# A change to a kernel

A Trainium2 kernel in Tile. Each change is traced through the code before it is run; then its result is given, and at the end why.

## The inputs

From the reference program:

~~~python
kernel_name = 'mk_sandwich_d1_jaxref_r8_143cb6'
~~~

The reference program's inputs, by name, type and shape:

~~~text
L0_attn_u: float32 [4, 1024, 256]
L0_attn_in_proj_kernel: float32 [256, 1288]
L0_attn_conv1d_weight: float32 [768, 4]
L0_attn_conv1d_bias: float32 [768]
L0_attn_dt_bias: float32 [8]
L0_attn_A_log: float32 [8]
L0_attn_D: float32 [8]
L0_attn_norm_weight: float32 [512]
L0_attn_out_proj_kernel: float32 [512, 256]
L0_ffn_gate_W_packed: int32 [2048, 128]
L0_ffn_gate_scales: float32 [2048, 8]
L0_ffn_up_W_packed: int32 [2048, 128]
L0_ffn_up_scales: float32 [2048, 8]
L0_ffn_down_W_packed: int32 [256, 1024]
L0_ffn_down_scales: float32 [256, 64]
~~~

## The kernel

This version passes the check below. Parts that the changes do not touch are left out, as marked.

~~~python
import math
from contextlib import ExitStack
import concourse.bass as bass
import concourse.tile as tile
from concourse import mybir
from concourse._compat import with_exitstack
F32 = mybir.dt.float32
I32 = mybir.dt.int32
U8 = mybir.dt.uint8
F8 = mybir.dt.float8e4
AF = mybir.ActivationFunctionType
ALU = mybir.AluOpType
PSUM = bass.MemoryType.PSUM
P = 128
EPS = 1e-5
NB, L, DM = 4, 1024, 256
DI, NH, HD, DS = 512, 8, 64, 128
DPROJ = 2 * DI + 2 * DS + NH
NF = (DI + 2 * DS) // P
SEGS = [(0, 0, 256), (0, 256, 256)] + [(b, 0, 512) for b in range(1, NB)] + \
    [(b, 512, 512) for b in range(NB)]
TMAX = 512
CMAX = TMAX // P
HALF = TMAX // 2
EARLY = 60000.0
FRONT = 2 + 1 + NF
MASKED = -1.0e30
MLP = 2048
NN = MLP // P
C0, C1 = 0.7978845608028654, 0.044715
class View:
    def __init__(self, buf, chain=()):
        self.buf, self.chain = buf, chain
    def __getitem__(self, at):
        return View(self.buf, self.chain + (lambda a: a[at],))
    def rearrange(self, *p, **k):
        return View(self.buf, self.chain + (lambda a: a.rearrange(*p, **k),))
    def bitcast(self, *p):
        return View(self.buf, self.chain + (lambda a: a.bitcast(*p),))
    def unsqueeze(self, *p):
        return View(self.buf, self.chain + (lambda a: a.unsqueeze(*p),))
    def to_broadcast(self, *p):
        return View(self.buf, self.chain + (lambda a: a.to_broadcast(*p),))
    def partition_broadcast(self, *p):
        return View(self.buf, self.chain + (lambda a: a.partition_broadcast(*p),))
    def on(self, slot):
        a = slot
        for f in self.chain:
            a = f(a)
        return a
class Buffer:
    def __init__(self, pool, kind):
        self.pool, self.slot, self.left, self.product = pool, None, 0, None
        self.kind = kind
        self.touched = []
class Pool:
    def __init__(self, slots, ahead=1):
        self.slots, self.ahead = slots, ahead
        self.free = [(0.0, k) for k in range(len(slots))]
        self.waiting, self.full = [], set()
    def get(self, kind=None):
        b = Buffer(self, kind)
        self.waiting.append(b)
        return View(b)
    def may_start(self, b):
        if b.slot is not None:
            return 0.0
        if not self.free:
            return None
        at = 0
        while at < self.ahead and at < len(self.waiting) and self.waiting[at] is not b:
            at += 1
        if at >= self.ahead or at >= len(self.waiting) or (at > 0 and len(self.free) < 2):
            return None
        return min(self.free)[0]
    def take(self, b):
        when, b.slot = min(self.free)
        assert b.kind != "seeded" or b.slot in self.full
        (self.full.add if b.kind else self.full.discard)(b.slot)
        self.free.remove((when, b.slot))
        self.waiting.remove(b)
class Step:
    pass
SLACK = {"SP": 1500.0, **{(e, "PE"): 600.0 for e in ("DVE", "ACT", "POOL")},
# ... lines 85 to 103 left out
class Recorder:
    ENGINES = {"tensor": "PE", "vector": "DVE", "scalar": "ACT", "gpsimd": "POOL", "sync": "SP"}
    def __init__(self, nc):
        self.nc, self.steps, self.key, self.floor = nc, [], None, 0.0
    def __getattr__(self, engine):
        if engine not in self.ENGINES:
            raise AttributeError(engine)
        return Queue(self, engine)
    def add(self, engine, name, args, kwargs):
        st = Step()
        st.engine, st.name, st.args, st.kwargs = engine, name, args, kwargs
        st.at, st.key, st.floor = len(self.steps), self.key, self.floor
        outs, ins = [], []
# ... lines 117 to 119 left out
        for k, a in kwargs.items():
            if isinstance(a, View):
                (outs if k in ("out", "accum_out") else ins).append(a)
        if name == "matmul" and not kwargs.get("start", True):
            ins.append(outs[0])
        before = {}
        st.buffers = []
        for write, views in ((False, ins), (True, outs)):
            for v in views:
                b = v.buf
                if b not in st.buffers:
                    st.buffers.append(b)
                a = v.on(b.pool.slots[0])
                for lo, hi in spans(a):
                    for lo2, hi2, w2, s2 in b.touched:
                        if s2 is not st and lo < hi2 and lo2 < hi and (write or w2):
                            flows = w2 and not write
                            before[s2] = before.get(s2, False) or flows
                        elif a.space == bass.MemoryType.PSUM and s2.engine != engine:
                            before.setdefault(s2, False)
        for write, views in ((False, ins), (True, outs)):
            for v in views:
                for lo, hi in spans(v.on(v.buf.pool.slots[0])):
                    if write:
                        v.buf.touched = [t for t in v.buf.touched
                                         if not (lo <= t[0] and t[1] <= hi and t[3] is not st)]
                    v.buf.touched.append((lo, hi, write, st))
        if engine == "PE":
            if outs[0].buf.product is not None:
                before.setdefault(outs[0].buf.product, False)
            outs[0].buf.product = st
        for b in st.buffers:
            b.left += 1
        st.before = before
        st.shapes = [tuple(v.on(v.buf.pool.slots[0]).shape) for v in outs + ins]
        st.pointers = sum(isinstance(kwargs.get(k), View) for k in ("bias", "scale"))
        st.space = [v.on(v.buf.pool.slots[0]).space for v in ins]
        st.bytes = 4
        for d in st.shapes[0]:
            st.bytes *= d
        st.n = max([1] + [self.width(s) for s in st.shapes])
        st.busy, st.after = self.weigh(st)
        self.steps.append(st)
        return st
    @staticmethod
    def width(shape):
        n = 1
        for d in shape[1:]:
            n *= d
        return n
    @staticmethod
    def weigh(st):
        e, n = st.engine, st.n
        if e == "PE":
            cols = Recorder.width(st.shapes[0])
            if st.name == "transpose":
                return max(109.0, cols * 0.42), 220.0
            return 2 * max(109.0, cols * 0.837), 220.0
        if e == "DVE":
            if st.name == "bn_stats":
                return 60 + n * 1.05, 130.0
            if st.name == "tensor_scalar" and bass.MemoryType.PSUM not in st.space:
                return 70 + n * 0.53, 130.0
            return 65 + n * 1.05 + (0 if st.name == "tensor_tensor" else 20), 130.0
        if e == "ACT":
            if st.name == "dma_start":
                return 500.0, 0.0
            acc = 93 if "accum_out" in st.kwargs else 0
            return 110 + n * 0.72 + 75 * st.pointers + acc, 160.0
        if e == "POOL":
            if ALU.pow in st.args:
                return 523.0, 70.0
            if st.name == "affine_select":
                return 40 + n * 1.0, 70.0
            return (250 if n < 40 else 60 + n * 1.9), 70.0
        return 60.0, 0.0
    def issue(self, tc, rank, patience):
        steps = self.steps
        follows = [[] for _ in steps]
        for st in steps:
            st.missing = len(st.before)
            st.ready = st.floor
            st.rank = rank(st)
            for b in st.before:
                follows[b.at].append(st)
        open_ = {e: [] for e in self.ENGINES.values()}
        for st in steps:
            if not st.missing:
                open_[st.engine].append(st)
        free = {e: 0.0 for e in open_}
        wires = {}
        order = []
        while len(order) < len(steps):
            best = None
            for e, sts in open_.items():
                when = {}
                for st in sts:
                    starts = [b.pool.may_start(b) for b in st.buffers]
                    if None not in starts:
                        when[st] = max(starts + [st.ready, free[e]])
                if when:
                    first = min(when.values()) + patience(e, min(when.values()))
                    pick = min((st for st in when if when[st] <= first),
                               key=lambda st: (st.rank, st.at))
                    if best is None or when[pick] < best[0]:
                        best = when[pick], pick
            assert best is not None, "the buffers do not suffice"
            t, st = best
            e = st.engine
            st.start = t
            free[e] = t + st.busy
            st.end = free[e] + st.after
            if st.name == "dma_start":
                begin = max(free[e], wires.get(e, 0.0))
                wires[e] = begin + st.bytes / 250.0
                st.end = wires[e] + 1900.0
            for b in st.buffers:
                if b.slot is None:
                    b.pool.take(b)
                b.left -= 1
                b.until = max(getattr(b, "until", 0.0), st.end)
                if not b.left:
                    b.pool.free.append((b.until, b.slot))
            open_[e].remove(st)
            order.append(st)
            for f in follows[st.at]:
                flows = f.before[st]
                if e == "PE" and f.engine == "PE":
                    r = st.start
                elif f.engine != e:
                    r = st.end + SLACK.get(e, SLACK.get((e, f.engine), 0.0))
                elif flows:
                    r = st.end
                else:
                    r = st.start
                f.ready = max(f.ready, r)
                f.missing -= 1
                if not f.missing:
                    open_[f.engine].append(f)
        self.order = order
        with tc.manual_schedule():
            for st in order:
                real = lambda a: a.on(a.buf.pool.slots[a.buf.slot]) if isinstance(a, View) else a
                getattr(getattr(self.nc, st.queue), st.name)(
                    *[real(a) for a in st.args], **{k: real(a) for k, a in st.kwargs.items()})
class Queue:
    def __init__(self, rec, queue):
        self.rec, self.queue = rec, queue
    def __getattr__(self, name):
        def call(*args, **kwargs):
            st = self.rec.add(Recorder.ENGINES[self.queue], name, args, kwargs)
            st.queue = self.queue
            return st
        return call
def rank(st):
    kind, s = st.key
    if kind == "ffn":
        return 25 + 10 * s if st.engine == "PE" else 5
    if kind == "down":
        return 27 + 10 * s
    return {"load": 0, "small": 11, "mix": 10 + 10 * s if s < 2 else 10 * s - 10, "w": 14 + 10 * s, "z": 13}[kind]
@with_exitstack
def mamba_ffn_kernel(
    ctx: ExitStack,
    tc: tile.TileContext,
    u: bass.AP,
    w_in: bass.AP,
    conv_w: bass.AP,
    conv_b: bass.AP,
    dt_bias: bass.AP,
    a_log: bass.AP,
    d_skip: bass.AP,
    norm_w: bass.AP,
    w_out: bass.AP,
    g_pack: bass.AP,
    g_scale: bass.AP,
    u_pack: bass.AP,
    u_scale: bass.AP,
    d_pack: bass.AP,
    d_scale: bass.AP,
    out: bass.AP,
):
    r = Recorder(tc.nc)
    sb = ctx.enter_context(tc.tile_pool(name="sb", bufs=1))
    psum = ctx.enter_context(tc.tile_pool(name="psum", bufs=1, space=PSUM))
    hbm = ctx.enter_context(tc.tile_pool(name="hbm", bufs=1, space=bass.MemoryType.DRAM))
    def pool(name, shape, k=1, ahead=2, of=None, dtype=F32):
        of = of or sb
        return Pool([of.tile(shape, dtype, name=f"{name}{j}") for j in range(k)], ahead)
    def fixed(name, shape):
        return pool(name, shape).get()
    def given(ap):
        return Pool([ap]).get()
    u, w_in, conv_w, conv_b, dt_bias, a_log, d_skip, norm_w, w_out = map(
        given, (u, w_in, conv_w, conv_b, dt_bias, a_log, d_skip, norm_w, w_out))
    g_pack, g_scale, u_pack, u_scale, d_pack, d_scale, out = map(
        given, (g_pack, g_scale, u_pack, u_scale, d_pack, d_scale, out))
    banks_a = pool("a", [P, 512], 2, 3, psum)
    banks_f = pool("f", [P, 512], 4, 2, psum)
    banks_d = pool("d", [P, 512], 2, 2, psum)
    pools = {
        "x": pool("x", [P, CMAX, DM], 3), "xnT": pool("xnT", [P, 2, TMAX]),
        "xc": pool("xc", [P, NF, TMAX]), "xn": pool("xn", [P, DM], 2, 3), "th": pool("th", [P, TMAX], 3, 3),
        "sz": pool("sz", [P, DI], 3), "e": pool("e", [P, NH, P], 2), "xt": pool("xt", [P, DI], 2),
        "bt": pool("bt", [P, DS], 2), "xdt": pool("xdt", [P, NH, HD], 2),
        "xw": pool("xw", [P, NH, HD], 2), "y": pool("y", [P, NH, HD], 3),
        "yo": pool("yo", [P, NH, HD]), "yT": pool("yT", [P, DI], 2), "xf": pool("xf", [P, 2, P], 2),
        "xfT": pool("xfT", [P, 2, TMAX], 2), "act": pool("act", [P, HALF], 3, 3),
        "fo": pool("fo", [P, DM], 2), "cst": pool("cst", [CMAX * NH, P], 2),
        "rows": pool("rows", [CMAX * NH, P], 2, of=hbm), "dec": pool("dec", [P, 3 * CMAX * NH], 2),
        "edge": pool("edge", [P, NF, 3], 2), "part": pool("part", [P, NF, 3], 2),
        **{k + who: pool(k + who, shape, 4, 4) for who in "mf"
           for k, shape in (("mv", [P, CMAX, 2]), ("st", [P, 6]), ("rs", [P, CMAX]))},
        "one": pool("one", [P, 1], 24, 8),
        **{k: pool(k, [P, CMAX * NH], 2)
           for k in ("dtv", "dte", "dtz", "dtz2", "dt", "da", "ncs", "dtd")},
    }
    def get(tag):
        return pools[tag].get()
    def rows_of(s):
        b, t0, T = SEGS[s]
        return b * L + t0, T
    shared = {}
    def by_segment(s, tag, cut):
        if s > 1:
            return cut(get(tag), slice(0, SEGS[s][2]))
        if tag not in shared:
            shared[tag] = get(tag)
        return cut(shared[tag], slice(SEGS[s][1], SEGS[s][1] + SEGS[s][2]))
    xs = {}
    def load_x(s):
        r0, T = rows_of(s)
        x = by_segment(s, "x", lambda t, c: t[:, c.start // P : c.stop // P, :])
        r.floor = (0.0, 12000.0, 30000.0)[min(s, 2)]
        r.sync.dma_start(out=x, in_=u[r0 : r0 + T, :].rearrange("(i p) d -> p i d", p=P))
        r.floor = 0.0
        xs[s] = x
    win = fixed("win", [P, 2, DPROJ])
    def load_win(c0, c1, queue=r.sync):
        queue.dma_start(out=win[:, :, c0:c1],
                         in_=w_in[:, c0:c1].rearrange("(k p) m -> p k m", p=P))
    r.key = ("load", 0)
    load_x(0)
    load_win(2 * DI, DPROJ)
    load_win(DI, 2 * DI)
    small_loads = {}
    for name, shape, src in (("dtb", [P, NH], dt_bias), ("aneg", [P, NH], a_log),
                             ("cw", [P, NF, 4], conv_w), ("cb", [P, NF], conv_b),
                             ("dsk", [P, NH], d_skip), ("nw", [P, DI // P], norm_w)):
        t = small_loads[name] = fixed(name, shape)
        if name == "cw":
            src = src.rearrange("p (f k) -> p f k", k=4)
        elif name in ("dtb", "aneg", "dsk"):
            src = src[0].partition_broadcast(P)
        r.scalar.dma_start(out=t, in_=src)
    dtb, aneg, cw, cb, dsk, nw = [small_loads[k] for k in ("dtb", "aneg", "cw", "cb", "dsk", "nw")]
    ident = fixed("ident", [P, P])
    r.gpsimd.memset(ident, 0.0)
    r.gpsimd.affine_select(out=ident, in_=ident, compare_op=ALU.not_equal, fill=1.0, base=0,
                           pattern=[[-1, P]], channel_multiplier=1)
    mhalf = fixed("mhalf", [P, CMAX])
    r.gpsimd.memset(mhalf, -0.5)
    upper = fixed("upper", [P, P])
    r.gpsimd.memset(upper, 1.0)
    r.gpsimd.affine_select(out=upper, in_=upper, compare_op=ALU.is_ge, fill=0.0,
                           base=0, pattern=[[1, P]], channel_multiplier=-1)
    lower = fixed("lower", [P, P])
    r.gpsimd.memset(lower, 1.0)
    r.gpsimd.affine_select(out=lower, in_=lower, compare_op=ALU.is_gt, fill=0.0,
                           base=0, pattern=[[-1, P]], channel_multiplier=1)
    ones = fixed("ones", [P, P])
    r.gpsimd.memset(ones, 1.0)
    wo = fixed("wo", [P, DI // P, DM])
    wide = fixed("wide", [P, 4 * MLP])
    wg, wu = [wide[:, j * 2 * MLP : (j + 1) * 2 * MLP].rearrange("p (k n) -> p k n", k=2)
              for j in range(2)]
    nblk = 2 * 7 * HALF
    blocks = [wide[:, j * nblk : (j + 1) * nblk].rearrange("p (m b c) -> p m b c", m=2, b=7)
              for j in range(2)]
    xsum = wide[:, 2 * nblk : 2 * nblk + 4 * HALF].rearrange("p (k c) -> p k c", k=4)
    sums = fixed("sums", [P, 4, HALF])
    stock = pool("stock", [NN // 4, P, 2, 7, HALF], of=hbm).get()
    wd = fixed("wd", [P, 2, MLP])
    state = [fixed(f"state{b}", [P, DI]) for b in range(NB)]
    tails = [fixed(f"tail{b}", [P, NF, 3]) for b in range(NB)]
    big = [fixed(f"big{j}", [P, 2 * MLP]) for j in range(2)]
    def over_heads(v, n):
        return v.unsqueeze(2).to_broadcast([P, NH, n])
    def little(tag, n):
        return get(tag)[:, :n]
    def rstd_of(var, n, factor=1.0):
        v = get("rsm")[:, :n]
        r.gpsimd.tensor_scalar(v, var, factor, EPS * factor, ALU.mult, ALU.add)
        r.gpsimd.tensor_tensor(v, v, mhalf[:, :n], ALU.pow)
        return v
    def stats_of(rows, who="m"):
        n = len(rows)
        mv = get("mv" + who)[:, :n, :]
        for i, row in enumerate(rows):
            st = get("st" + who)
            r.vector.bn_stats(st, row)
            r.vector.bn_aggr(mv[:, i, :], st)
        return mv
    def prepare_small():
        r.scalar.activation(aneg, aneg, AF.Exp)
        r.vector.tensor_scalar_mul(aneg, aneg, -1.0)
        r.vector.tensor_scalar_mul(cw, cw, 0.5)
        r.vector.tensor_scalar_mul(cb, cb, 0.5)
    def prepare_z():
        load_win(0, DI, r.scalar)
        for kk in range(2):
            r.scalar.activation(win[:, kk, 0:DI], win[:, kk, 0:DI], AF.Copy, scale=0.5)
    def prepare_wo():
        r.scalar.dma_start(out=wo, in_=w_out.rearrange("(c p) m -> p c m", p=P))
        n = DI // P
        mean = fixed("mean", [P, n])
        for c in range(n):
            r.scalar.activation(wo[:, c, :], wo[:, c, :], AF.Identity, scale=nw[:, c : c + 1],
                                accum_out=mean[:, c : c + 1])
        r.gpsimd.tensor_scalar(mean, mean, 1.0 / DM, 0.0, ALU.mult, ALU.add)
        for c in range(n):
            r.gpsimd.tensor_tensor(wo[:, c, :], wo[:, c, :],
                                   mean[:, c : c + 1].to_broadcast([P, DM]), ALU.subtract)
    def unpack(pack, scale, room, dst, queues, own, spare=None):
        w, sc = room[:, :MLP].bitcast(I32), room[:, MLP:]
        queues[0].dma_start(out=w, in_=pack)
        queues[1].dma_start(out=sc, in_=scale.unsqueeze(1).to_broadcast([8, 16, MLP]))
        if spare is None:
            by, lo, hi = [get("th") for _ in range(3)]
        else:
            by, lo, hi = [spare[:, k * 512 : (k + 1) * 512] for k in range(3)]
        sg = get("yo").rearrange("p h c -> p (h c)").bitcast(I32)
        r.scalar.copy(by.bitcast(U8), w.bitcast(U8).rearrange("p (n k) -> p n k", k=4)[:, :, 0])
        by, lo, hi = by.bitcast(I32), lo.bitcast(I32), hi.bitcast(I32)
        r.vector.tensor_scalar(lo, by, 0x07070707, 2, ALU.bitwise_and, ALU.logical_shift_left)
        r.vector.tensor_scalar(sg, by, 4, 0x80808080 - (1 << 32),
                               ALU.logical_shift_left, ALU.bitwise_and)
        r.vector.tensor_tensor(lo, lo, sg, ALU.bitwise_or)
        r.vector.tensor_scalar(hi, by, 2, 0x1C1C1C1C, ALU.logical_shift_right, ALU.bitwise_and)
        r.vector.tensor_scalar(sg, by, 0x80808080 - (1 << 32), None, ALU.bitwise_and)
        r.vector.tensor_tensor(hi, hi, sg, ALU.bitwise_or)
        for q in range(4):
            cols = slice(q * 512, (q + 1) * 512)
            for par, codes in enumerate((lo, hi)):
                (r.vector if q < own else r.gpsimd).tensor_tensor(
                    dst[:, par, cols], codes.bitcast(F8)[:, cols], sc[:, cols], ALU.mult)
    def weight_sums():
        for m, w in enumerate((wg, wu)):
            for b, (kk, c0) in enumerate(((0, 0), (1, 0), (1, MLP // 2))):
                r.sync.dma_start(
                    out=stock[:, :, m, b, :].rearrange("k p c -> p k c"),
                    in_=w[:, kk, c0 : c0 + MLP // 2].rearrange("p (k c) -> p k c", c=HALF))
            for k in range(NN // 4):
                lo = slice(k * HALF, (k + 1) * HALF)
                hi = slice(MLP // 2 + k * HALF, MLP // 2 + (k + 1) * HALF)
                a11, a12, a21, a22 = w[:, 0, lo], w[:, 1, lo], w[:, 0, hi], w[:, 1, hi]
                t = sums
                r.gpsimd.tensor_tensor(t[:, 0, :], a21, a22, ALU.add)
                r.gpsimd.tensor_tensor(t[:, 1, :], t[:, 0, :], a11, ALU.subtract)
                r.gpsimd.tensor_tensor(t[:, 2, :], a11, a21, ALU.subtract)
                r.gpsimd.tensor_tensor(t[:, 3, :], a12, t[:, 1, :], ALU.subtract)
                r.sync.dma_start(out=stock[k, :, m, 3:7, :], in_=t)
    xfT = {}
    def mixer(s):
        b, t0, T = SEGS[s]
        NC = T // P
        W = NC * NH
        v_ = {}
        def ps_a():
            v_["n"] = v_.get("n", 0) + 1
            if s == 0:
                return banks_f.get()
            return (banks_d if s == 1 and v_["n"] % 2 else banks_a).get()
        def norm_in():
            x = v_["x"] = xs[s]
# ... lines 495 to 507 left out
        def step_sizes():
            xnT = v_["xnT"]
            pdt = ps_a()
            for i in range(NC):
                for kk in range(2):
                    r.tensor.matmul(pdt[:, i * NH : (i + 1) * NH],
                                     lhsT=xnT[:, kk, i * P : (i + 1) * P],
                                     rhs=win[:, kk, DPROJ - NH : DPROJ],
                                     start=(kk == 0), stop=(kk == 1))
            v = little("dtv", W)
            r.vector.tensor_tensor(v.rearrange("p (i h) -> p i h", h=NH),
                                    pdt[:, :W].rearrange("p (i h) -> p i h", h=NH),
                                    dtb.unsqueeze(1).to_broadcast([P, NC, NH]), ALU.add)
            e = little("dte", W)
            r.vector.scalar_tensor_tensor(e, v, -1.0, v, ALU.mult, ALU.max)
            r.scalar.activation(e, e, AF.Exp, scale=-1.0)
            z = little("dtz", W)
            r.vector.tensor_scalar(z, e, 2.0, None, ALU.add)
            r.vector.reciprocal(z, z)
            r.vector.tensor_tensor(z, z, e, ALU.mult)
            z2 = little("dtz2", W)
            r.vector.tensor_tensor(z2, z, z, ALU.mult)
            r.vector.tensor_scalar(e, z2, 1.0 / 17.0, None, ALU.mult)
            for k in (15, 13, 11, 9, 7, 5, 3):
                r.vector.scalar_tensor_tensor(e, e, 1.0 / k, z2, ALU.add, ALU.mult)
            r.vector.scalar_tensor_tensor(e, e, 1.0, z, ALU.add, ALU.mult)
            r.vector.tensor_scalar(e, e, 2.0, None, ALU.mult)
            dt = v_["dt"] = little("dt", W)
            r.vector.scalar_tensor_tensor(dt, v, 0.0, e, ALU.max, ALU.add)
            da = v_["da"] = little("da", W)
            r.vector.tensor_tensor(da.rearrange("p (i h) -> p i h", h=NH),
                                    dt.rearrange("p (i h) -> p i h", h=NH),
                                    aneg.unsqueeze(1).to_broadcast([P, NC, NH]), ALU.mult)
        def decays():
            dt, da = v_["dt"], v_["da"]
            pct = ps_a()
            r.tensor.matmul(pct[:W, :P], lhsT=da, rhs=upper, start=True, stop=True)
            cst = get("cst")[:W, :]
            r.scalar.copy(cst, pct[:W, :P])
            rows = v_["rows"] = get("rows")[:W, :]
            r.sync.dma_start(out=rows, in_=cst)
            pcs = ps_a()
            for j, m in enumerate((upper, lower, ones)):
                r.tensor.matmul(pcs[:, j * W : (j + 1) * W], lhsT=m, rhs=da,
                                 start=True, stop=True)
            dec = get("dec")[:, : 3 * W]
            r.scalar.activation(dec, pcs[:, : 3 * W], AF.Exp)
            dec = v_["dec"] = dec.rearrange("p (a w) -> p a w", a=3)
            ncs = v_["ncs"] = little("ncs", W)
            r.vector.tensor_scalar(ncs, pcs[:, :W], -1.0, None, ALU.mult)
            dtd = v_["dtd"] = little("dtd", W)
            r.vector.tensor_tensor(dtd, dt, dec[:, 1, :], ALU.mult)
        def carried():
# ... lines 561 to 566 left out
            for k in range(3):
                n = 3 - k
                to = part if k else edge
                r.gpsimd.tensor_tensor(to[:, :, :n], tail[:, :, k:],
                                        cw[:, :, k : k + 1].to_broadcast([P, NF, n]), ALU.mult)
                if k:
                    r.gpsimd.tensor_tensor(edge[:, :, :n], edge[:, :, :n], part[:, :, :n],
                                            ALU.add)
        def features(f):
            xnT, xc = v_["xnT"], v_["xc"]
            pp = ps_a()
            for kk in range(2):
                r.tensor.matmul(pp[:, :T], lhsT=win[:, kk, DI + f * P : DI + (f + 1) * P],
                                 rhs=xnT[:, kk, :], start=(kk == 0), stop=(kk == 1))
            h = xc[:, f, :]
            r.scalar.activation(h, pp[:, :T], AF.Identity, scale=cw[:, f, 3:4],
                                 bias=cb[:, f : f + 1])
            if t0 + T < L:
                r.scalar.copy(tails[b][:, f, :], pp[:, T - 3 : T])
            if t0 > 0:
                r.vector.tensor_tensor(h[:, 0:3], h[:, 0:3], v_["edge"][:, f, :], ALU.add)
# ... lines 588 to 591 left out
            th = get("th")[:, :T]
            r.scalar.activation(th, h, AF.Tanh)
            r.vector.scalar_tensor_tensor(h, th, 1.0, h, ALU.add, ALU.mult)
        def inner(i):
            if i == 0 and s + 1 < len(SEGS) and s + 1 not in xs:
                load_x(s + 1)
            xnT, xc = v_["xnT"], v_["xc"]
            tok = slice(i * P, (i + 1) * P)
            hs = slice(i * NH, (i + 1) * NH)
            last = t0 + T == L and i == NC - 1
            n = f"{s}_{i}"
            e_ = v_["e", i] = get("e")
            r.sync.dma_start(out=e_, in_=v_["rows"][hs, :].partition_broadcast(P))
            r.gpsimd.affine_select(out=e_, in_=e_, compare_op=ALU.is_ge, fill=MASKED, base=0,
                                    pattern=[[0, NH], [1, P]], channel_multiplier=-1)
            for h in range(NH):
                j = i * NH + h
                r.scalar.activation(e_[:, h, :], e_[:, h, :], AF.Exp,
                                     bias=v_["ncs"][:, j : j + 1])
            px = ps_a()
            for f in range(4):
                r.tensor.transpose(px[:, f * P : (f + 1) * P], xc[:, f, tok], ident)
            xt = get("xt")
            r.scalar.copy(xt, px)
            xt = xt.rearrange("p (h c) -> p h c", c=HD)
            xdt = v_["xdt", i] = get("xdt")
            r.vector.tensor_tensor(xdt, xt, over_heads(v_["dt"][:, hs], HD), ALU.mult)
            if not last:
                xw = v_["xw", i] = get("xw")
                r.vector.tensor_tensor(xw, xt, over_heads(v_["dtd"][:, hs], HD), ALU.mult)
            y = v_["y", i] = get("y")
            r.gpsimd.tensor_tensor(y, xt, over_heads(dsk, HD), ALU.mult)
            pgb = ps_a()
            r.tensor.matmul(pgb[:, :P], lhsT=xc[:, 4, tok], rhs=xc[:, 5, tok],
                             start=True, stop=True)
            r.tensor.transpose(pgb[:, P : 2 * P], xc[:, 4, tok], ident)
            bt = v_["bt", i] = get("bt")
            r.scalar.copy(bt, pgb[:, P : 2 * P])
            r.vector.tensor_tensor(e_, e_, pgb[:, :P].unsqueeze(1).to_broadcast([P, NH, P]),
                                    ALU.mult)
        def gate(i):
            xnT = v_["xnT"]
            tok = slice(i * P, (i + 1) * P)
            pz = ps_a()
            for kk in range(2):
                r.tensor.matmul(pz, lhsT=xnT[:, kk, tok], rhs=win[:, kk, 0:DI],
                                 start=(kk == 0), stop=(kk == 1))
            sz = v_["sz", i] = get("sz")
            r.scalar.activation(sz, pz, AF.Tanh)
            r.vector.scalar_tensor_tensor(sz, sz, 1.0, pz, ALU.add, ALU.mult)
# ... lines 642 to 672 left out
        def gated(i):
            n = f"{s}_{i}"
            yf = v_["y", i].rearrange("p h c -> p (h c)")
            sz = v_["sz", i]
            r.vector.tensor_tensor(yf, yf, sz, ALU.mult)
            ssq = v_["ssq", i] = get("one")
            r.scalar.activation(sz, yf, AF.Square, accum_out=ssq)
            pyT = ps_a()
            for c in range(4):
                r.tensor.transpose(pyT[:, c * P : (c + 1) * P], yf[:, c * P : (c + 1) * P], ident)
            yT = v_["yT", i] = get("yT")
            r.scalar.copy(yT, pyT)
# ... lines 685 to 706 left out
        def turned(i):
            if i == 0:
                xfT[s] = by_segment(s, "xfT", lambda t, c: t[:, :, c])
            pfT = ps_a()
            for kk in range(2):
                r.tensor.transpose(pfT[:, kk * P : (kk + 1) * P], v_["xf", i][:, kk, :], ident)
            r.scalar.copy(xfT[s][:, :, i * P : (i + 1) * P],
                           pfT[:, : 2 * P].rearrange("p (k t) -> p k t", k=2))
# ... lines 715 to 729 left out
    def gelu(a, g):
        r.scalar.activation(a, g, AF.Square, scale=math.sqrt(C1))
        r.vector.scalar_tensor_tensor(a, a, 1.0, g, ALU.add, ALU.mult)
        r.scalar.activation(a, a, AF.Tanh, scale=C0)
        r.vector.scalar_tensor_tensor(a, a, 1.0, g, ALU.add, ALU.mult)
    def ffn(s):
        b, t0, T = SEGS[s]
        r0, _ = rows_of(s)
        NC = T // P
# ... lines 739 to 745 left out
        v_ = {}
        def widen(n):
            cols = slice(n * P, (n + 1) * P)
            bank = banks_f.get("full")
            for m, w in enumerate((wg, wu)):
                for kk in range(2):
                    r.tensor.matmul(bank[:, m * T : (m + 1) * T], lhsT=w[:, kk, cols],
                                    rhs=xfT[s][:, kk, :], start=(m == 0 and kk == 0),
                                    stop=(kk == 1), skip_group_check=True)
            a = get("act")
            gelu(a, bank[:, :T])
            r.vector.tensor_tensor(at[:, n, :], a, bank[:, T : 2 * T], ALU.mult)
        def fetch(k):
            r.sync.dma_start(out=blocks[k % 2], in_=stock[k])
        def token_sums():
            x = xfT[s]
            t = v_["sums"] = xsum
            b11, b12 = x[:, 0, :HALF], x[:, 0, HALF:]
            b21, b22 = x[:, 1, :HALF], x[:, 1, HALF:]
            r.vector.tensor_tensor(t[:, 0, :], b12, b11, ALU.subtract)
            r.vector.tensor_tensor(t[:, 1, :], b22, t[:, 0, :], ALU.subtract)
            r.vector.tensor_tensor(t[:, 2, :], b22, b12, ALU.subtract)
            r.vector.tensor_tensor(t[:, 3, :], b21, t[:, 1, :], ALU.subtract)
            v_["raw"] = b11, b21, b22
        def product(m, j, out, blk, x, start=False):
            r.tensor.matmul(out, lhsT=blocks[j // 2 % 2][:, m, blk, j % 2 * P : j % 2 * P + P],
                            rhs=x, start=start, stop=True, skip_group_check=True)
        def seven(m, j, c22=None):
            b11, b21, b22 = v_["raw"]
            t1, t2, t3, t4 = [v_["sums"][:, k, :] for k in range(4)]
# ... lines 776 to 791 left out
        def widen_pair(j):
            g = big[1][:, j % 2 * 2 * TMAX : (j % 2 + 1) * 2 * TMAX]
            a = big[1][:, (j % 2 + 2) * 2 * TMAX : (j % 2 + 3) * 2 * TMAX]
            one, two = seven(0, j, g[:, HALF : 2 * HALF])
            r.scalar.copy(g[:, :HALF], one[:, :HALF])
            r.scalar.copy(g[:, TMAX:], two)
            gelu(a, g)
            one, two = seven(1, j)
            r.vector.tensor_tensor(at[j % 4][:, :TMAX], a[:, :TMAX], one, ALU.mult)
            r.vector.tensor_tensor(at[j % 4][:, TMAX:], a[:, TMAX:], two, ALU.mult)
        def narrow(tiles):
            r.key = ("down", s)
            if not tiles[0]:
                v_["pd"] = [banks_d.get() for i in range(0, NC, 2)]
            for i in range(NC):
                pd = v_["pd"][i // 2][:, i % 2 * DM : (i % 2 + 1) * DM]
                for n in tiles:
                    tt, par = divmod(n, 2)
                    r.tensor.matmul(pd, lhsT=inter[n][i], rhs=wd[:, par, tt * DM : (tt + 1) * DM],
                                    start=(n == 0 and i % 2 == 0), stop=(n == NN - 1),
                                    skip_group_check=True)
            r.key = ("ffn", s)
        def finish(i):
            x = xs[s]
            pd = v_["pd"][i // 2][:, i % 2 * DM : (i % 2 + 1) * DM]
            om = stats_of([pd], "f")
            q = get("rsf")[:, 0:1]
            r.gpsimd.tensor_scalar(q, om[:, 0, 1:2], 1.0, EPS * 2.0 ** -10, ALU.mult, ALU.add)
            r.gpsimd.tensor_tensor(q, q, mhalf[:, 0:1], ALU.pow)
            o = get("fo")
            r.vector.tensor_scalar(o, pd, om[:, 0, 0:1], q, ALU.subtract, ALU.mult)
            r.gpsimd.tensor_tensor(o, o, x[:, i, :], ALU.add)
            r.sync.dma_start(out=out[r0 + i * P : r0 + (i + 1) * P, :], in_=o)
        if s < 2:
            steps = [lambda n=n: widen(n) for n in range(NN)]
            steps += [lambda n=n: narrow((n,)) for n in range(NN)]
        else:
            steps = [token_sums]
            for j in range(NN // 2):
                if j % 2 == 0:
                    steps.append(lambda k=j // 2: fetch(k))
                steps.append(lambda j=j: widen_pair(j))
                steps.append(lambda j=j: narrow((j, j + 8)))
        return steps + [lambda i=i: finish(i) for i in range(NC)]
    r.key = ("small", 0)
    prepare_small()
    ns = len(SEGS)
    mix = [mixer(s) for s in range(ns)]
    def do(kind, s, steps):
        for step in steps:
            r.key = (kind, s)
            step()
    do("mix", 0, mix[0][:FRONT])
    r.key = ("w", 0)
    r.floor = 3000.0
    unpack(u_pack, u_scale, big[1], wu, (r.sync, r.scalar), 0, wd[:, 1, :])
    r.key = ("z", 0)
    prepare_z()
    r.key = ("w", 0)
    unpack(g_pack, g_scale, big[0], wg, (r.scalar, r.scalar), 2, wd[:, 0, :])
    r.key = ("z", 0)
    prepare_wo()
    load_x(1)
    do("mix", 0, mix[0][FRONT:])
    do("mix", 1, mix[1][:FRONT])
    do("mix", 1, mix[1][FRONT:])
    for s in range(ns):
        steps = ffn(s)
        if s == 0:
            do("ffn", 0, steps[:4])
            r.key, r.floor = ("w", 1), 22000.0
            unpack(d_pack, d_scale, big[1], wd, (r.sync, r.sync), 0)
            r.floor = 0.0
            steps = steps[4:]
        do("ffn", s, steps)
        if s == 0:
            r.key = ("w", 2)
            weight_sums()
        if s + 2 < ns:
            do("mix", s + 2, mix[s + 2])
    r.issue(tc, rank, lambda e, at: 150.0 if at < EARLY else 30.0)
def kernel(**inputs):
    import numpy as np
    import concourse.bacc as bacc
    from concourse.bass_utils import run_bass_kernel_spmd
    g = {k: np.asarray(v) for k, v in inputs.items()}
    def by_feature(a):
        k = a.reshape(a.shape[0] // P, P, -1)
        return k.transpose(1, 0, 2).reshape(P, -1)
    def by_row(a):
        return a.reshape(MLP // 256, P, 2, -1).transpose(3, 0, 2, 1).reshape(-1, MLP)
    def by_tile(a):
        return a.reshape(8, -1, DM).transpose(1, 0, 2).reshape(-1, MLP)
    ins = [
        ("u", g["L0_attn_u"].reshape(NB * L, DM)),
        ("w_in", g["L0_attn_in_proj_kernel"]),
# ... lines 888 to 893 left out
        ("w_out", g["L0_attn_out_proj_kernel"]),
        ("g_pack", by_row(g["L0_ffn_gate_W_packed"])),
        ("g_scale", by_row(g["L0_ffn_gate_scales"])),
        ("u_pack", by_row(g["L0_ffn_up_W_packed"])),
        ("u_scale", by_row(g["L0_ffn_up_scales"])),
        ("d_pack", by_tile(g["L0_ffn_down_W_packed"].T)),
        ("d_scale", by_tile(g["L0_ffn_down_scales"].T)),
    ]
    nc = bacc.Bacc("TRN2", target_bir_lowering=False, num_devices=1)
    arrays, args = {}, []
    for name, a in ins:
        a = np.ascontiguousarray(a)
        arrays[f"in_{name}_dram"] = a
        args.append(nc.dram_tensor(f"in_{name}_dram", a.shape, mybir.dt.from_np(a.dtype),
                                   kind="ExternalInput").ap())
    args.append(nc.dram_tensor("out_dram", (NB * L, DM), F32, kind="ExternalOutput").ap())
# ... lines 910 to 914 left out
~~~

## The check

Each version is built for the chip and then run in the instruction-level simulator with its race detector on. The run must end, and the outputs must be finite and agree with the reference within bounds. A version can fail by a data race, a semaphore race, a deadlock, NaN or inf, wrong values, a read of memory that it has not written, or a refusal by the build. The simulator fills memory that was never written with NaN and refuses most reads of bytes that still belong to an earlier tile. Tile gives a tile its slot at its first write; tiles of one tag take their slots in the order in which the code first writes them, while other ready work may be reordered; a deadlock over slots is found when the kernel is built.

## Change 1, to the kernel above

~~~diff
--- before.py
+++ after.py
@@ -152,6 +152,8 @@
             b.left += 1
         st.before = before
         st.shapes = [tuple(v.on(v.buf.pool.slots[0]).shape) for v in outs + ins]
+        st.repeats = any(x == 0 and n > 1 for v in ins for x, n in
+                         v.on(v.buf.pool.slots[0]).ap)
         st.pointers = sum(isinstance(kwargs.get(k), View) for k in ("bias", "scale"))
         st.space = [v.on(v.buf.pool.slots[0]).space for v in ins]
         st.bytes = 4
@@ -187,6 +189,8 @@
             acc = 93 if "accum_out" in st.kwargs else 0
             return 110 + n * 0.72 + 75 * st.pointers + acc, 160.0
         if e == "POOL":
+            if st.name == "memset":
+                return 60 + n * 1.2, 70.0
             if ALU.pow in st.args:
                 return 523.0, 70.0
             if st.name == "affine_select":
@@ -207,7 +211,7 @@
             if not st.missing:
                 open_[st.engine].append(st)
         free = {e: 0.0 for e in open_}
-        wires = {}
+        wires = 0.0
         order = []
         while len(order) < len(steps):
             best = None
@@ -227,12 +231,11 @@
             t, st = best
             e = st.engine
             st.start = t
-            free[e] = t + st.busy
+            free[e] = t + st.busy * (1.0 if e == "PE" and t < EARLY else 1.0)
             st.end = free[e] + st.after
             if st.name == "dma_start":
-                begin = max(free[e], wires.get(e, 0.0))
-                wires[e] = begin + st.bytes / 250.0
-                st.end = wires[e] + 1900.0
+                wires = max(free[e], wires) + st.bytes / (130.0 if st.repeats else 330.0)
+                st.end = wires + 1900.0
             for b in st.buffers:
                 if b.slot is None:
                     b.pool.take(b)
@@ -277,7 +280,7 @@
         return 25 + 10 * s if st.engine == "PE" else 5
     if kind == "down":
         return 27 + 10 * s
-    return {"load": 0, "small": 11, "mix": 10 + 10 * s if s < 2 else 10 * s - 10, "w": 14 + 10 * s, "z": 13}[kind]
+    return {"load": 0, "small": 11, "mix": 10 + 10 * s if s < 2 else 10 * s - 10, "w": 14 + 10 * s, "z": 13, "const": 12}[kind]
 @with_exitstack
 def mamba_ffn_kernel(
     ctx: ExitStack,
@@ -350,7 +353,7 @@
     def load_x(s):
         r0, T = rows_of(s)
         x = by_segment(s, "x", lambda t, c: t[:, c.start // P : c.stop // P, :])
-        r.floor = (0.0, 12000.0, 30000.0)[min(s, 2)]
+        r.floor = (0.0, 26000.0, 40000.0)[min(s, 2)]
         r.sync.dma_start(out=x, in_=u[r0 : r0 + T, :].rearrange("(i p) d -> p i d", p=P))
         r.floor = 0.0
         xs[s] = x
@@ -371,7 +374,7 @@
             src = src.rearrange("p (f k) -> p f k", k=4)
         elif name in ("dtb", "aneg", "dsk"):
             src = src[0].partition_broadcast(P)
-        r.scalar.dma_start(out=t, in_=src)
+        r.sync.dma_start(out=t, in_=src)
     dtb, aneg, cw, cb, dsk, nw = [small_loads[k] for k in ("dtb", "aneg", "cw", "cb", "dsk", "nw")]
     ident = fixed("ident", [P, P])
     r.gpsimd.memset(ident, 0.0)
@@ -379,6 +382,7 @@
                            pattern=[[-1, P]], channel_multiplier=1)
     mhalf = fixed("mhalf", [P, CMAX])
     r.gpsimd.memset(mhalf, -0.5)
+    r.key = ("const", 0)
     upper = fixed("upper", [P, P])
     r.gpsimd.memset(upper, 1.0)
     r.gpsimd.affine_select(out=upper, in_=upper, compare_op=ALU.is_ge, fill=0.0,
@@ -389,6 +393,12 @@
                            base=0, pattern=[[-1, P]], channel_multiplier=1)
     ones = fixed("ones", [P, P])
     r.gpsimd.memset(ones, 1.0)
+    spread = fixed("spread", [8, P])
+    r.gpsimd.memset(spread, 1.0)
+    r.gpsimd.affine_select(out=spread, in_=spread, compare_op=ALU.is_ge, fill=0.0,
+                           base=0, pattern=[[1, P]], channel_multiplier=-16)
+    r.gpsimd.affine_select(out=spread, in_=spread, compare_op=ALU.is_ge, fill=0.0,
+                           base=15, pattern=[[-1, P]], channel_multiplier=16)
     wo = fixed("wo", [P, DI // P, DM])
     wide = fixed("wide", [P, 4 * MLP])
     wg, wu = [wide[:, j * 2 * MLP : (j + 1) * 2 * MLP].rearrange("p (k n) -> p k n", k=2)
@@ -423,14 +433,18 @@
     def prepare_small():
         r.scalar.activation(aneg, aneg, AF.Exp)
         r.vector.tensor_scalar_mul(aneg, aneg, -1.0)
+        r.floor = 7500.0
         r.vector.tensor_scalar_mul(cw, cw, 0.5)
         r.vector.tensor_scalar_mul(cb, cb, 0.5)
-    def prepare_z():
+        r.floor = 0.0
+    def prepare_z(use):
         load_win(0, DI, r.scalar)
+        r.floor = use
         for kk in range(2):
             r.scalar.activation(win[:, kk, 0:DI], win[:, kk, 0:DI], AF.Copy, scale=0.5)
-    def prepare_wo():
+    def prepare_wo(use):
         r.scalar.dma_start(out=wo, in_=w_out.rearrange("(c p) m -> p c m", p=P))
+        r.floor = use
         n = DI // P
         mean = fixed("mean", [P, n])
         for c in range(n):
@@ -440,10 +454,14 @@
         for c in range(n):
             r.gpsimd.tensor_tensor(wo[:, c, :], wo[:, c, :],
                                    mean[:, c : c + 1].to_broadcast([P, DM]), ALU.subtract)
-    def unpack(pack, scale, room, dst, queues, own, spare=None):
+    def unpack(pack, scale, room, dst, queues, spare=None, by_product=False, use=0.0):
         w, sc = room[:, :MLP].bitcast(I32), room[:, MLP:]
         queues[0].dma_start(out=w, in_=pack)
-        queues[1].dma_start(out=sc, in_=scale.unsqueeze(1).to_broadcast([8, 16, MLP]))
+        if by_product:
+            queues[1].dma_start(out=sc[:8, :], in_=scale)
+        else:
+            queues[1].dma_start(out=sc, in_=scale.unsqueeze(1).to_broadcast([8, 16, MLP]))
+        r.floor = use
         if spare is None:
             by, lo, hi = [get("th") for _ in range(3)]
         else:
@@ -460,9 +478,13 @@
         r.vector.tensor_tensor(hi, hi, sg, ALU.bitwise_or)
         for q in range(4):
             cols = slice(q * 512, (q + 1) * 512)
+            by_column = sc[:, cols]
+            if by_product:
+                by_column = banks_d.get()
+                r.tensor.matmul(by_column, lhsT=spread, rhs=sc[:8, cols], start=True, stop=True)
             for par, codes in enumerate((lo, hi)):
-                (r.vector if q < own else r.gpsimd).tensor_tensor(
-                    dst[:, par, cols], codes.bitcast(F8)[:, cols], sc[:, cols], ALU.mult)
+                (r.vector if by_product else r.gpsimd).tensor_tensor(
+                    dst[:, par, cols], codes.bitcast(F8)[:, cols], by_column, ALU.mult)
     def weight_sums():
         for m, w in enumerate((wg, wu)):
             for b, (kk, c0) in enumerate(((0, 0), (1, 0), (1, MLP // 2))):
@@ -540,12 +562,13 @@
                                     aneg.unsqueeze(1).to_broadcast([P, NC, NH]), ALU.mult)
         def decays():
             dt, da = v_["dt"], v_["da"]
-            pct = ps_a()
-            r.tensor.matmul(pct[:W, :P], lhsT=da, rhs=upper, start=True, stop=True)
-            cst = get("cst")[:W, :]
-            r.scalar.copy(cst, pct[:W, :P])
-            rows = v_["rows"] = get("rows")[:W, :]
-            r.sync.dma_start(out=rows, in_=cst)
+            if s > 0:
+                pct = ps_a()
+                r.tensor.matmul(pct[:W, :P], lhsT=da, rhs=upper, start=True, stop=True)
+                cst = get("cst")[:W, :]
+                r.scalar.copy(cst, pct[:W, :P])
+                rows = v_["rows"] = get("rows")[:W, :]
+                r.sync.dma_start(out=rows, in_=cst)
             pcs = ps_a()
             for j, m in enumerate((upper, lower, ones)):
                 r.tensor.matmul(pcs[:, j * W : (j + 1) * W], lhsT=m, rhs=da,
@@ -601,13 +624,26 @@
             last = t0 + T == L and i == NC - 1
             n = f"{s}_{i}"
             e_ = v_["e", i] = get("e")
-            r.sync.dma_start(out=e_, in_=v_["rows"][hs, :].partition_broadcast(P))
-            r.gpsimd.affine_select(out=e_, in_=e_, compare_op=ALU.is_ge, fill=MASKED, base=0,
-                                    pattern=[[0, NH], [1, P]], channel_multiplier=-1)
+            if s == 0:
+                raw = []
+                for h in range(NH):
+                    if h % 4 == 0:
+                        bank = banks_d.get()
+                    raw.append(bank[:, h % 4 * P : (h % 4 + 1) * P])
+                    j = i * NH + h
+                    r.tensor.matmul(raw[h], lhsT=v_["da"][:, j : j + 1].to_broadcast([P, P]),
+                                    rhs=upper, start=True, stop=True)
+            else:
+                r.sync.dma_start(out=e_, in_=v_["rows"][hs, :].partition_broadcast(P))
+                r.gpsimd.affine_select(out=e_, in_=e_, compare_op=ALU.is_ge, fill=MASKED, base=0,
+                                        pattern=[[0, NH], [1, P]], channel_multiplier=-1)
+                raw = [e_[:, h, :] for h in range(NH)]
             for h in range(NH):
                 j = i * NH + h
-                r.scalar.activation(e_[:, h, :], e_[:, h, :], AF.Exp,
-                                     bias=v_["ncs"][:, j : j + 1])
+                r.scalar.activation(e_[:, h, :], raw[h], AF.Exp, bias=v_["ncs"][:, j : j + 1])
+            if s == 0:
+                r.gpsimd.affine_select(out=e_, in_=e_, compare_op=ALU.is_ge, fill=0.0, base=0,
+                                        pattern=[[0, NH], [1, P]], channel_multiplier=-1)
             px = ps_a()
             for f in range(4):
                 r.tensor.transpose(px[:, f * P : (f + 1) * P], xc[:, f, tok], ident)
@@ -842,15 +878,15 @@
             r.key = (kind, s)
             step()
     do("mix", 0, mix[0][:FRONT])
-    r.key = ("w", 0)
-    r.floor = 3000.0
-    unpack(u_pack, u_scale, big[1], wu, (r.sync, r.scalar), 0, wd[:, 1, :])
-    r.key = ("z", 0)
-    prepare_z()
-    r.key = ("w", 0)
-    unpack(g_pack, g_scale, big[0], wg, (r.scalar, r.scalar), 2, wd[:, 0, :])
-    r.key = ("z", 0)
-    prepare_wo()
+    r.key, r.floor = ("w", 0), 2500.0
+    unpack(u_pack, u_scale, big[1], wu, (r.scalar, r.scalar), wd[:, 1, :], use=14000.0)
+    r.key, r.floor = ("w", 0), 2500.0
+    unpack(g_pack, g_scale, big[0], wg, (r.scalar, r.scalar), wd[:, 0, :], True, use=18000.0)
+    r.key, r.floor = ("z", 0), 2500.0
+    prepare_z(18000.0)
+    r.key, r.floor = ("z", 0), 2500.0
+    prepare_wo(22000.0)
+    r.floor = 0.0
     load_x(1)
     do("mix", 0, mix[0][FRONT:])
     do("mix", 1, mix[1][:FRONT])
@@ -859,14 +895,15 @@
         steps = ffn(s)
         if s == 0:
             do("ffn", 0, steps[:4])
-            r.key, r.floor = ("w", 1), 22000.0
-            unpack(d_pack, d_scale, big[1], wd, (r.sync, r.sync), 0)
+            r.key, r.floor = ("w", 1), 40000.0
+            unpack(d_pack, d_scale, big[1], wd, (r.sync, r.sync), use=64000.0)
             r.floor = 0.0
             steps = steps[4:]
         do("ffn", s, steps)
         if s == 0:
-            r.key = ("w", 2)
+            r.key, r.floor = ("w", 2), 75000.0
             weight_sums()
+            r.floor = 0.0
         if s + 2 < ns:
             do("mix", s + 2, mix[s + 2])
     r.issue(tc, rank, lambda e, at: 150.0 if at < EARLY else 30.0)
~~~

### Trace

1. Hunks, in order.
- `add`: new `st.repeats`, read from `.ap` of the inputs.
- `weigh`, `issue`: memset cost, one `wires` value, a factor that is 1.0 either way.
- `rank`: new kind "const".
- `load_x`: later floors. Small loads move from `r.scalar` to `r.sync`.
- New tile `spread` [8, 128]: a memset and two `affine_select`.
- `prepare_small`, `prepare_z(use)`, `prepare_wo(use)`: floors only.
- `unpack`: `by_product` loads `sc[:8, :]` and expands it by matmul into `banks_d`; `own` is gone.
- `decays`: `pct`, `cst`, `rows` skipped for s == 0.
- `inner`, s == 0: eight matmuls into two `banks_d` buffers, Exp from PSUM into `e_`, then `affine_select` with `fill=0.0`.
- Main body: new argument lists, recording order and floors.

2. Scheduler hunks. `.ap` is a list of [step, count] pairs, so `for x, n in` unpacks. "const" is in the rank table. Costs and floors move the issue order and, through `b.until`, which slot a buffer takes; `st.before` still holds every overlap edge within a buffer, and a slot returns to `pool.free` only at `not b.left`, after all its users are in `order`. Small loads on `r.sync` carry no cast, so the queue is legal.

3. Does `spread` hold the right pattern? The convention follows from `upper`: keep where c − p ≥ 0. The first select keeps c − 16p ≥ 0, the second 15 − c + 16p ≥ 0. Row 0 keeps columns 0..15, row 3 keeps 48..63, row 7 keeps 112..127. The product `spread.T @ sc[:8, cols]` gives partition m the row m // 16, which matches the old `to_broadcast([8, 16, MLP])`. The three instructions are on GpSimd and work partition by partition; `add` records read-after-write edges between them.

4. `unpack` arguments and reads. Call u: `spare=wd[:, 1, :]`, `by_product` False, so GpSimd multiplies with SBUF `sc[:, cols]`, as `own=0` did. Call g: `spare=wd[:, 0, :]`, `True`. The DMA writes partitions 0..7 of `big[0][:, 2048:]`, and the matmul reads exactly `sc[:8, cols]`; the view `sc[:, cols]` is replaced before use. K = 8, output [128, 512] fp32, one bank, `start=True`. The multiply runs on `r.vector` with one PSUM input. The Trainium skill, page "PSUM — Partial Sum Buffer", allows VectorE one PSUM tensor input and GpSimd none; both rules hold. Partitions 8..127 of those `big[0]` columns are no longer written here; the use of `at` is in left-out lines of `ffn`, and the printed lines show `at[...]` only as an output.

5. Can the pools starve? `banks_d` has 2 slots and `ahead=2`. Get order: four from `unpack` g, then two for each `inner` of segment 0, segment 1's odd `ps_a()`, then `narrow`. A second waiter starts only with both slots free, so `inner(0)` waits until three g buffers are taken. Those need `sc`, `spread`, `lo`, `hi` (in `wd`) and `sg` from "yo" (one slot). u gets "yo" first, g second, and the mixer later, the same order as before. None of these depends on `inner`, so no cycle forms. Within `inner`, bank A (h 0..3) and bank B (h 4..7) are released by the Exp steps, which need only `e_` (2 slots) and `ncs`. The assertion `b.kind != "seeded"` concerns buffers got with a kind; the printed `banks_d.get()` calls pass none.

6. Removed block in `decays`. `v_["rows"]` is read in the printed lines only in the `else` branch of `inner`, where s > 0. `v_["n"]` parity matters only for s == 1, whose `ps_a()` calls are unchanged.

7. New matmuls in `inner`. Segment 0: T = 256, NC = 2, W = 16, j = 0..15. `lhsT` is `da[:, j]` repeated over 128 columns with step 0 on a free dimension, shape [128, 128]. So raw[m, c] = Σ_k da[k, j]·upper[k, c] = cs[c] for every m, the same as the old broadcast row. The Trainium skill does not say whether a zero step is refused on the stationary operand; its column-step range for fast weight load includes 0 and is not about fp32. This stays an open risk. Four `start=True` matmuls share a bank on disjoint columns: h = 0 columns 0..127, h = 3 columns 384..511. Each clears bits, not data, and none accumulates. For the bank, `add` puts an edge between any two engines on a PSUM buffer; all four matmuls are recorded before the Exp steps, so ScalarE's reads follow them.

8. What does Exp see now? Before, `fill=MASKED` came first, and for c < p the argument was −1e30 + ncs, giving 0. Now `activation(e_[:, h, :], raw[h], AF.Exp, bias=ncs)` runs on the whole square. The argument at (p, c) is cs[c] − cs[p]. `da = dt·aneg` with `aneg = −exp(a_log)` and dt > 0, so cs falls along the chunk. For c ≥ p the argument is ≤ 0. For c < p it is positive: the sum of dt·exp(a_log) over tokens c+1..p. At (p = 127, c = 0) it spans 127 tokens. fp32 exp overflows above about 88.7, so an average dt·exp(a_log) above 0.70 in any of 8 heads and 2 chunks produces inf in `e_`.

9. Is that average reached? `dt` is softplus of `pdt + dtb`: `max(v, 0) + log(1 + e^{-|v|})`. At v = 0 it is 0.693; softplus is convex, so a spread of v around 0 raises the mean. With `a_log` = 0 the sum is 127 × 0.693 = 88.0 at zero spread, next to the limit, and any head with larger `a_log` or bias passes it. With a strongly negative `dt_bias` (dt near 0.01) and exp(a_log) up to 16, the sum is near 20 and stays finite. The input values are not printed. The series runs to 1/17, which suits e = exp(−|v|) near 1, that is v near 0; that points to the first case without proving it.

10. Does the later select remove the inf? `affine_select(... fill=0.0 ...)` keeps c − p ≥ 0 and replaces the rest by 0.0. It selects rather than multiplies, and it is recorded before `tensor_tensor(e_, e_, pgb ...)`, with an overlap edge on `e_`. So inf never meets a product, and the values reaching later code equal the old ones. The inf does stand in `e_` between the Exp write and the select, which reads it as input.

11. Weighing. No race, slot cycle or unwritten read follows from steps 2 to 7. The refusal of the zero-step `lhsT` is possible and unsupported by any printed rule. The overflow of step 8 is independent of schedule and depends only on the data; step 9 makes it likely for some head. The final output would be finite by step 10, so a pass remains if an intermediate inf is tolerated or dt is small. This non-finite value on the way counts as a failure, and the forecast is inf in `e_` at the first `inner` of segment 0.

Verdict before the run: it produces NaN or inf (chance of passing: 42 in 100).

### Result

The version produced NaN or inf.

~~~text
NonfiniteError: dt.float32@d1_70_set+256:[[512, 128], [1, 128]]_acted has 1479 nonfinite elements, 9.027099609375%
~~~

## Trying a fix

Step 8 found it. 1479 of the 128 × 128 Exp results (9.027%) are nonfinite; their input is columns 256..383 of bank `d1`, thus `raw[2]` or `raw[6]`. `fill=0.0` comes after Exp. A repair must mask the argument first, in SBUF, since GpSimd cannot touch PSUM.

~~~diff
--- before.py
+++ after.py
@@ -626,23 +626,22 @@
             e_ = v_["e", i] = get("e")
             if s == 0:
-                raw = []
                 for h in range(NH):
                     if h % 4 == 0:
                         bank = banks_d.get()
-                    raw.append(bank[:, h % 4 * P : (h % 4 + 1) * P])
                     j = i * NH + h
-                    r.tensor.matmul(raw[h], lhsT=v_["da"][:, j : j + 1].to_broadcast([P, P]),
+                    r.tensor.matmul(bank[:, h % 4 * P : (h % 4 + 1) * P],
+                                    lhsT=v_["da"][:, j : j + 1].to_broadcast([P, P]),
                                     rhs=upper, start=True, stop=True)
+                    if h % 4 == 3:
+                        r.scalar.copy(e_[:, h - 3 : h + 1, :],
+                                      bank[:, : 4 * P].rearrange("p (h c) -> p h c", c=P))
             else:
                 r.sync.dma_start(out=e_, in_=v_["rows"][hs, :].partition_broadcast(P))
-                r.gpsimd.affine_select(out=e_, in_=e_, compare_op=ALU.is_ge, fill=MASKED, base=0,
-                                        pattern=[[0, NH], [1, P]], channel_multiplier=-1)
-                raw = [e_[:, h, :] for h in range(NH)]
+            r.gpsimd.affine_select(out=e_, in_=e_, compare_op=ALU.is_ge, fill=MASKED, base=0,
+                                    pattern=[[0, NH], [1, P]], channel_multiplier=-1)
             for h in range(NH):
                 j = i * NH + h
-                r.scalar.activation(e_[:, h, :], raw[h], AF.Exp, bias=v_["ncs"][:, j : j + 1])
-            if s == 0:
-                r.gpsimd.affine_select(out=e_, in_=e_, compare_op=ALU.is_ge, fill=0.0, base=0,
-                                        pattern=[[0, NH], [1, P]], channel_multiplier=-1)
+                r.scalar.activation(e_[:, h, :], e_[:, h, :], AF.Exp,
+                                     bias=v_["ncs"][:, j : j + 1])
             px = ps_a()
             for f in range(4):
~~~

Exp now sees arguments at or near 0 and below for c ≥ p, and about −1e30 elsewhere, so it cannot overflow. Two copies of four heads fill all of `e_` before the select and release each bank without waiting for `ncs`. No tile or slot is added, and the overlap edges order matmul, copy, select and Exp. The remaining risk is a later fault in change 1 that the early stop hid, such as the use of `big[0]` or the new issue order. Chance of passing: 86 in 100.

The patched version passed the check.

The run confirms that the mask ahead of Exp suffices; the patched version was not run on a chip. The patch cures the fault: no unmasked argument reaches Exp. It gives up Exp straight from PSUM and adds two copies per `inner` of segment 0. "A repair must mask the argument first, in SBUF" is too strong: VectorE reads PSUM and could clamp the argument at 0 there.

## Why change 1 failed

The rule that decides the case comes from the message: the check stops at a non-finite activation result, whatever a later instruction writes over it. Before the change, the `fill=MASKED` select ahead of the Exp protected these lines for every segment. By the code, the `fill=0.0` select would have replaced those elements with 0.0, so likely only the checker objects; not run on a chip.

The trace in hindsight. Step 8 decided it, and it holds. Step 9 rested on a guess about unprinted inputs, and the length of the series is no evidence for it: e = exp(−|v|) lies between 0 and 1 for every v, and a series that must hold for any v has to be accurate up to e = 1. The result confirms the overflow but not whether dt or `a_log` is the large factor. Step 4 rested partly on left-out lines of `ffn`. Two doubts are settled for the check: an inf in an activation result is not tolerated, and the build accepts the zero-step `lhsT` of step 7, which the patched version keeps. That settles nothing about the chip.

To carry over. When a change moves a causal mask from before an Exp to after it, compute the sign and size of the Exp argument on the masked side; a positive argument above about 88.7 overflows, and the check stops at the activation even if a select overwrites the result later.
